# A change to a kernel

A Trainium2 kernel in Tile for eight cores. Each change is traced through the code before it is run; then its result is given, and at the end why.

## The inputs

From the reference program:

~~~python
kernel_name = 'mk_vit_tower_d1_tok_img512_r4_fbbe28'
~~~

The reference program's inputs, by name, type and shape, before any split over the cores:

~~~text
x: bfloat16 [8, 1, 128, 128]
L0_tok_W1_w: bfloat16 [128, 256]
L0_tok_W1_b: bfloat16 [128]
L0_tok_W1_sw: bfloat16 [128, 256]
L0_tok_W1_sb: bfloat16 [128]
L0_tok_W2_w: bfloat16 [128, 256]
L0_tok_W2_b: bfloat16 [128]
L0_tok_W2_sw: bfloat16 [128, 256]
L0_tok_W2_sb: bfloat16 [128]
L0_tok_W3_w: bfloat16 [128, 128]
L0_tok_W3_b: bfloat16 [128]
L0_tok_eps_in1: bfloat16 [256]
L0_tok_eps_out1: bfloat16 [128]
L0_tok_eps_in2: bfloat16 [256]
L0_tok_eps_out2: bfloat16 [128]
L0_attn_Wqkv: bfloat16 [384, 128]
L0_attn_bqkv: bfloat16 [384]
L0_attn_Wproj: bfloat16 [128, 128]
L0_attn_bproj: bfloat16 [128]
L0_ffn_ln_g: bfloat16 [128]
L0_ffn_ln_b: bfloat16 [128]
L0_ffn_wg_group: bfloat16 [128, 4]
L0_ffn_wg_inner: bfloat16 [4, 128, 8]
L0_ffn_W1: bfloat16 [4, 8, 128, 512]
L0_ffn_b1: bfloat16 [4, 8, 512]
L0_ffn_W2: bfloat16 [4, 8, 512, 128]
L0_ffn_b2: bfloat16 [4, 8, 128]
L0_ffn_gln_g: bfloat16 [4, 128]
L0_ffn_gln_b: bfloat16 [4, 128]
~~~

## The kernel

This version passes the check below.

~~~python
import math
import ml_dtypes
import numpy as np
from concourse import bass, mybir
BF = mybir.dt.bfloat16
F32 = mybir.dt.float32
A = mybir.ActivationFunctionType
OP = mybir.AluOpType
AX = mybir.AxisListType
EPS = 1e-5
EPS2 = EPS * EPS / (1 + EPS)
def input_shard_spec():
    g = ("core_a", "core_b")
    return {
        "x": (("core_a", "core_b", "hbm"), None, None, None),
        "L0_ffn_W1": (g, "hbm", None, None),
        "L0_ffn_W2": (g, "hbm", None, None),
        "L0_ffn_b1": (g, "hbm", None),
        "L0_ffn_b2": (g, "hbm", None),
    }
def _hilo(a):
    hi = a.astype(ml_dtypes.bfloat16)
    lo = (a - hi.astype(np.float64)).astype(ml_dtypes.bfloat16)
    return hi, lo
def _split3(v):
    p = []
    for _ in range(3):
        p.append(float(ml_dtypes.bfloat16(v - sum(p))))
    return p
def _order():
    return np.arange(64).reshape(16, 2, 2).transpose(1, 0, 2).reshape(64)
def _consts():
    bf = ml_dtypes.bfloat16
    pos = np.arange(64, dtype=np.float64)[:, None]
    div = np.exp(np.arange(0, 128, 2, dtype=np.float64) * (-math.log(10000.0) / 128))
    pe = np.stack([np.sin(pos * div), np.cos(pos * div)], -1).reshape(64, 128)
    pe = pe[_order()]
    h1, l1 = _hilo((pe - pe.mean(1, keepdims=True)).T)
    h2, l2 = _hilo(pe)
    c1 = np.concatenate([h1, l1, np.concatenate([h2, l2], 0)], 1).astype(bf)
    fr = 1.0 / 10000.0 ** (np.arange(0, 16, 2, dtype=np.float64) / 16)
    th = np.outer(_order().astype(np.float64), fr)
    idx = (np.arange(128) % 16) // 2
    m0 = np.arange(128) % 32 < 16
    cf = np.zeros((128, 131), np.float32)
    cf[:, 0:64] = np.cos(th)[:, idx].T
    cf[:, 64:128] = np.sin(th)[:, idx].T
    cf[:, 128] = 0.25 * m0
    cf[:, 129] = 0.25 * ~m0
    cf[:, 130] = 1.0
    return c1, cf
def kernel(tc, ins, outs):
    nc = tc.nc
    T, V, S, G, SP = nc.tensor, nc.vector, nc.scalar, nc.gpsimd, nc.sync
    out = outs[0]
    c1_d, cf_d = [nc.inline_tensor(a, name=n) for a, n in zip(_consts(), ("c1", "cf"))]
    i_ = lambda n: ins["L0_" + n]
    col = lambda d: d.rearrange("(c p) -> p c", p=128)
    with (
        tc.manual_schedule(),
        tc.sbuf_pool(name="sb", bufs=1) as pool,
        tc.psum_pool(name="ps", bufs=1) as pp,
    ):
        def after(first, then):
            tc.add_manual_dep(
                then.ins, first.ins.name,
                mybir.DependencyInfo(mybir.DependencyClass.Sync, mybir.DependencyReason.DATA), reason="early wait",
            )
        def see(*first):
            m = V.memset(sb([1, 1], F32, f"see{len(sees)}")[:], 0.0)
            sees.append(m)
            for f in first:
                after(f, m)
        sees = []
        def sb(shape, dt, name):
            return pool.tile(shape, dt, name=name)
        def mm(o, l, r, start=True, stop=True, **k):
            return T.matmul(o, l, r, start=start, stop=stop, **k)
        bc = lambda ap, n: ap.to_broadcast([128, n])
        zall = sb([128, 2, 8, 32], BF, "zall")
        wall = nc.dram_tensor("wall", [32, 2, 8, 32], BF)
        recs = [sb([128, 2, 8, 32], BF, f"rec{e}") for e in range(4)]
        every = [sb([128, 256], BF, f"every{h}") for h in range(2)]
        hct_ = pp.tile([128, 512], F32, name="hct")
        res_ = pp.tile([128, 512], F32, name="res")
        hct, res = hct_[:, 0:64], res_[0:64, 0:128]
        def bank(pl, name, tag, bufs):
            return pl.tile([128, 512], F32, name=name, tag=tag, bufs=bufs)
        xt = sb([8, 8, 256], BF, "xt")
        cc1 = sb([128, 640], BF, "cc1")
        cen, eye = cc1[:, 0:128], cc1[:, 128:256]
        cf = sb([128, 131], F32, "cf")
        w1 = sb([128, 256], BF, "w1")
        w2 = sb([128, 256], BF, "w2")
        sw1 = sb([128, 256], BF, "sw1")
        sw2 = sb([128, 256], BF, "sw2")
        eps = sb([128, 6], BF, "eps")
        bb = sb([128, 2], BF, "bb")
        sbb = sb([128, 2], BF, "sbb")
        w3 = sb([128, 128], BF, "w3")
        wqkv = sb([128, 3, 128], BF, "wqkv")
        wproj = sb([128, 128], BF, "wproj")
        bcols = sb([128, 5], BF, "bcols")
        wgi = sb([128, 4, 8], BF, "wgi")
        wgg = sb([128, 4], BF, "wgg")
        lng = sb([128, 2], BF, "lng")
        glng = sb([128, 128], BF, "glng")
        glnb = sb([128, 128], BF, "glnb")
        fw1 = sb([128, 4, 512], BF, "fw1")
        fw2 = sb([128, 4, 4, 128], BF, "fw2")
        fb1 = sb([128, 4, 4], BF, "fb1")
        fb2 = sb([128, 4], BF, "fb2")
        S.preload_act_table_set("abs_reciprocal_sqrt_and_small")
        onesb = sb([128, 128], BF, "onesb")
        V.memset(onesb[:], 1.0)
        G.dma_start(out=eps[:, 2:4], in_=col(i_("tok_eps_in2")))
        G.affine_select(
            out=eye, in_=onesb[:], pattern=[[-1, 128]], compare_op=OP.is_equal, fill=0.0, base=0, channel_multiplier=1
        )
        for k in range(2):
            G.dma_start(out=sbb[:, k : k + 1], in_=col(i_(f"tok_W{k + 1}_sb")))
            G.dma_start(out=bb[:, k : k + 1], in_=col(i_(f"tok_W{k + 1}_b")))
        G.dma_start(out=cc1[:, 384:640], in_=c1_d[:, :])
        G.dma_start(out=cf[:], in_=cf_d[:, :])
        ld = lambda o, i: SP.dma_start(out=o, in_=i)
        ld(eps[:, 4:5], col(i_("tok_eps_out1")))
        ld(eps[:, 5:6], col(i_("tok_eps_out2")))
        ld(eps[:, 0:2], col(i_("tok_eps_in1")))
        ld(xt[:].rearrange("b a (r c) -> b (a r) c", c=16), ins["x"][0, 0].rearrange("h (b c) -> b h c", c=16))
        ld(w1[:], i_("tok_W1_w")[:, :])
        ld(sw1[:], i_("tok_W1_sw")[:, :])
        ld(w2[:], i_("tok_W2_w")[:, :])
        ld(sw2[:], i_("tok_W2_sw")[:, :])
        ld(w3[:], i_("tok_W3_w")[:, :])
        ld(wqkv[:, 0:2, :], i_("attn_Wqkv")[0:256, :].rearrange("(t p) c -> p t c", p=128))
        ld(bcols[:, 1:4], col(i_("attn_bqkv")))
        ld(bcols[:, 0:1], col(i_("tok_W3_b")))
        ld(wqkv[:, 2, :], i_("attn_Wqkv")[256:384, :])
        ld(wproj[:], i_("attn_Wproj")[:, :])
        ld(fw1[:], i_("ffn_W1").rearrange("a b d h -> d (a b) h"))
        ld(bcols[:, 4:5], col(i_("attn_bproj")))
        ld(lng[:, 0:1], col(i_("ffn_ln_g")))
        ld(lng[:, 1:2], col(i_("ffn_ln_b")))
        ld(wgi[:], i_("ffn_wg_inner").rearrange("g d e -> d g e"))
        ld(wgg[:], i_("ffn_wg_group")[:, :])
        ld(fb1[:], i_("ffn_b1").rearrange("a b (p c) -> p (a b) c", c=4))
        ld(fw2[:], i_("ffn_W2").rearrange("a b (p c) d -> p (a b) c d", c=4))
        lane = ld(fb2[:], i_("ffn_b2").rearrange("a b d -> d (a b)"))
        ld(glng[:], i_("ffn_gln_g")[:, :].unsqueeze(1).to_broadcast([4, 32, 128]))
        V.memset(glnb[:], 0.0)
        ld(glnb[32:36, :], i_("ffn_gln_b")[:, :])
        pid = SP.partition_id()
        epsc = sb([128, 1], F32, "epsc")
        V.memset(epsc[:], 2.0**-60)
        epsw = sb([128, 2, 128], BF, "epsw")
        epsr = sb([128, 2], BF, "epsr")
        V.memset(epsw[:], 0.0)
        V.memset(epsr[:], 0.0)
        for k in (3, 2, 1):
            for n, v in enumerate((EPS, EPS2)):
                V.memset(epsw[0:k, n, :], _split3(v)[k - 1])
                V.memset(epsr[0:k, 1 - n : 2 - n], _split3(v)[k - 1])
        onef = sb([128, 128], BF, "onef")
        V.memset(onef[:], 1.0)
        onesd = sb([128, 128], BF, "onesd")
        V.memset(onesd[:], 1.0 / 128)
        browb = sb([64, 40], F32, "browb")
        G.memset(browb[:], 0.0)
        G.memset(browb[:, 36:40], -1e30)
        gwall = sb([128, 40], F32, "gwall")
        wt = sb([128, 128], BF, "wt")
        fr = sb([128, 128], BF, "fr")
        wtT = sb([128, 128], BF, "wtT")
        bhi, blo = sb([128, 128], BF, "bhi"), sb([128, 128], BF, "blo")
        G.memset(gwall[:], 0.0)
        vblk = sb([128, 640], BF, "vblk")
        oblk = sb([128, 640], BF, "oblk")
        G.memset(vblk[:], 0.0)
        G.memset(oblk[:], 0.0)
        def blk(tl, s2):
            v = tl[s2 * 64 : s2 * 64 + 64, :].rearrange("p (a x) -> p a x", x=320)[:, :, s2 * 32 : s2 * 32 + 288]
            return v.rearrange("p a (t y) -> p a t y", y=144)[:, :, :, 0:16]
        V.tensor_scalar(out=cen, in0=eye, scalar1=-1.0 / 128, scalar2=None, op0=OP.add)
        e2 = eye.rearrange("p (i two) -> p i two", two=2)
        p2 = cc1[:, 256:384].rearrange("p (i two) -> p i two", two=2)
        V.tensor_scalar(out=p2[:, :, 0], in0=e2[:, :, 1], scalar1=-1.0, scalar2=None, op0=OP.mult)
        V.tensor_copy(p2[:, :, 1], e2[:, :, 0])
        neye = sb([128, 128], BF, "neye")
        S.activation(neye[:], eye, A.Copy, scale=-1.0)
        eye2 = sb([128, 64], BF, "eye2")
        eyef = sb([128, 128], F32, "eyef")
        S.activation(eyef[:], eye, A.Copy)
        dms = []
        def dm(n):
            for _ in range(n):
                mm(res_[:, 128:256], eye, eye, start=not dms, skip_group_check=True)
                dms.append(1)
        pxy_cm = tc.psum_pool(name="pxy", bufs=1)
        pxy = pxy_cm.__enter__()
        pair = lambda n: pxy.tile([128, 2, 512], F32, name=n, tag="xy")
        pa_cm = tc.psum_pool(name="pa", bufs=1)
        pa = pa_cm.__enter__()
        dm(19)
        ab = sb([128, 6], F32, "ab")
        fe = sb([128, 6], F32, "fe")
        V.scalar_tensor_tensor(out=ab[:], in0=eps[:], scalar=-1.0, in1=eps[:], op0=OP.mult, op1=OP.max)
        S.activation(ab[:], ab[:], A.Abs_reciprocal_sqrt, bias=epsc[:])
        S.preload_act_table_set("mish")
        px = pair("px")[:, 0, 0:128].rearrange("p (c t) -> p c t", c=2)
        for c in range(2):
            for k in range(8):
                mm(
                    px[:, c, :].rearrange("p (h k b j) -> p k b h j", h=2, k=8, b=2)[:, k],
                    xt[:, k, c * 128 : (c + 1) * 128], eye[:8, :8].rearrange("p (b h j) -> p b h j", b=2, h=2),
                )
        xT = sb([128, 2, 64], BF, "xT")
        V.tensor_tensor(out=fe[:], in0=ab[:], in1=eps[:], op=OP.mult)
        deo = sb([128, 2, 128], BF, "deo")
        for j in range(2):
            V.tensor_scalar(out=deo[:, j, :], in0=eye, scalar1=fe[:, 4 + j : 5 + j], scalar2=None, op0=OP.mult)
        V.tensor_copy(xT[:], px)
        xe = sb([128, 2, 2, 64], BF, "xe")
        def scale_x(j):
            V.tensor_tensor(
                out=xe[:, j], in0=px, in1=fe[:, 2 * j : 2 * j + 2].unsqueeze(2).to_broadcast([128, 2, 64]), op=OP.mult
            )
        wT = sb([128, 2, 2, 2, 128], BF, "wT")
        wtile = lambda n: bank(pa, n, "w", 4)
        def tr(n, m, rh):
            d = wtile(n)[:, 0:256].rearrange("p (c h) -> p c h", c=2)
            for c in range(2):
                mm(d[:, c, :], m[:, c * 128 : (c + 1) * 128], rh)
            return d
        bn = sb([128, 2], F32, "bn")
        def bias(j):
            V.scalar_tensor_tensor(
                out=bn[:, j : j + 1], in0=sbb[:, j : j + 1], scalar=fe[:, 4 + j : 5 + j], in1=bb[:, j : j + 1],
                op0=OP.mult, op1=OP.add,
            )
        def linear(j, k, g_):
            for c in range(2):
                mm(g_, wT[:, j, k, c, :], (xe[:, j] if k else xT)[:, c, :], start=k + c == 0, stop=k + c == 2)
        d0 = tr("pw0", w1, eye)
        S.activation(wT[:, 0, 0], d0, A.Copy)
        scale_x(0)
        bias(0)
        d1 = tr("psw0", sw1, deo[:, 0, :])
        V.tensor_copy(wT[:, 0, 1], d1)
        d2 = tr("pw1", w2, eye)
        S.activation(wT[:, 1, 0], d2, A.Copy)
        scale_x(1)
        dm(1)
        d3 = tr("psw1", sw2, deo[:, 1, :])
        S.activation(wT[:, 1, 1], d3, A.Copy)
        pg0 = wtile("pg0")[:, 0:64]
        linear(0, 0, pg0)
        linear(0, 1, pg0)
        p3 = wtile("p3")
        mm(p3[:, 0:256], w3[:], cc1[:, 0:256])
        gate = sb([128, 64], F32, "gate")
        S.activation(gate[:], pg0, A.Mish, bias=bn[:, 0:1])
        bias(1)
        w3T = sb([128, 2, 128], BF, "w3T")
        S.activation(w3T[:].rearrange("p a b -> p (a b)"), p3[:, 0:256], A.Copy)
        pg1 = wtile("pg1")[:, 0:64]
        linear(1, 0, pg1)
        linear(1, 1, pg1)
        wqT = sb([128, 5, 128], BF, "wqT")
        pq = [wtile(f"pq{t}") for t in range(2)]
        for t in (1, 0):
            mm(pq[t][:, 0:256], wqkv[:, t, :], cc1[:, 128:384])
        S.activation(wqT[:, 2:4, :].rearrange("p a b -> p (a b)"), pq[1][:, 0:256], A.Copy)
        S.preload_act_table_set("abs_reciprocal_sqrt_and_small")
        seen = sb([128, 3], F32, "seen")
        V.tensor_tensor(out=seen[:, 0:1], in0=gate[:, 0:1], in1=bn[:, 1:2], op=OP.add)
        xi = sb([128, 64], BF, "xi")
        V.scalar_tensor_tensor(out=xi[:], in0=pg1, scalar=bn[:, 1:2], in1=gate[:], op0=OP.add, op1=OP.mult)
        mm(hct, eye, cc1[:, 384:448], stop=False)
        mm(hct, eye, cc1[:, 448:512], start=False, stop=False)
        pb = wtile("pb")[:, 0:6].rearrange("p (b a) -> p b a", a=2)
        for ty in range(2):
            w = cc1[:, 128 + ty * 128 : 256 + ty * 128]
            for b in range(3):
                mm(pb[:, b, ty : ty + 1], w, bcols[:, 1 + b // 2 : 2 + b // 2])
        mm(hct, cen, bc(bcols[:, 0:1], 64), start=False, stop=False)
        mm(hct, w3T[:, 0, :], xi[:], start=False)
        V.tensor_copy(wqT[:, 0:2, :].rearrange("p a b -> p (a b)"), pq[0][:, 0:256])
        pv = wtile("pv")[:, 0:64]
        mm(pv, epsw[:, 0, :], onef[:, 0:64], stop=False)
        pbm = sb([128, 3, 2], F32, "pbm")
        V.tensor_tensor(out=pbm[:], in0=pb, in1=cf[:, 128:131].unsqueeze(2).to_broadcast([128, 3, 2]), op=OP.mult)
        hs = sb([128, 64], BF, "hs")
        V.tensor_copy(hs[:], hct)
        par = sb([128, 2, 64], BF, "par")
        G.tensor_copy(par[:], cf[:, 128:130].unsqueeze(2).to_broadcast([128, 2, 64]))
        sq = sb([128, 64], BF, "sq")
        V.tensor_tensor(out=sq[:], in0=hs[:], in1=hs[:], op=OP.mult)
        V.tensor_copy(seen[:, 1:2], par[:, 0, 0:1])
        rb = sb([128, 3, 64], BF, "rb")
        rbt = sb([128, 3, 2, 64], F32, "rbt")
        G.tensor_tensor(
            out=rbt[:], in0=cf[:, 0:128].rearrange("p (k c) -> p k c", k=2).unsqueeze(1).to_broadcast([128, 3, 2, 64]),
            in1=pbm[:].unsqueeze(3).to_broadcast([128, 3, 2, 64]), op=OP.mult,
        )
        G.tensor_tensor(out=rb[:], in0=rbt[:, :, 0, :], in1=rbt[:, :, 1, :], op=OP.add)
        G.tensor_tensor(out=eye2[:], in0=eye[:, 0:64], in1=eye[:, 64:128], op=OP.add)
        for s2 in range(2):
            G.memset(blk(oblk, s2), 1.0)
        sel = sb([128, 32], BF, "sel")
        G.tensor_tensor(out=sel[:], in0=eye2[:, 0:32], in1=eye2[:, 32:64], op=OP.add)
        wt_m = None
        for t in (wt, wtT, fr, bhi, blo):
            z_ = G.memset(t[:], 0.0)
            wt_m = z_ if t is wt else wt_m
        epsq = sb([128, 128], BF, "epsq")
        G.memset(every[1][:, 0:64], 0.0)
        nil, nils = sb([128, 2], BF, "nil"), sb([128, 8, 2], BF, "nils")
        G.memset(nil[:], 0.0)
        pqk = [wtile(n)[:, 0:128].rearrange("p (b t) -> p b t", b=2) for n in ("pqq", "pqk")]
        for qk in (0, 1):
            for ty in range(2):
                mm(pqk[qk][:, ty, :], wqT[:, 2 * qk + ty, :], hs[:])
        mm(pv, onesd[:], sq[:], start=False)
        pvp = pair("pvp")
        mm(pvp[:, 0, 0:128], wqkv[:, 2, :], eye)
        mm(pvp[:, 1, 0:256], wproj[:], cc1[:, 0:256])
        dm(16)
        rsm = sb([128, 64], F32, "rsm")
        S.activation(rsm[:], pv, A.Abs_reciprocal_sqrt)
        wpT = sb([128, 2, 128], BF, "wpT")
        S.activation(wqT[:, 4, :], pvp[:, 0, 0:128], A.Copy)
        S.activation(wpT[:].rearrange("p a b -> p (a b)"), pvp[:, 1, 0:256], A.Copy)
        S.preload_act_table_set("natural_log_exp_and_others")
        rt = sb([128, 2, 2, 64], F32, "rt")
        cs = cf[:, 0:128].rearrange("p (a b) -> p a b", a=2)
        rot = sb([128, 2, 64], F32, "rot")
        for qk in (0, 1):
            V.tensor_tensor(out=rt[:, qk], in0=pqk[qk], in1=cs, op=OP.mult)
        rots = [
            V.tensor_tensor(out=rot[:, qk, :], in0=rt[:, qk, 0, :], in1=rt[:, qk, 1, :], op=OP.add) for qk in (0, 1)
        ]
        see(rots[0])
        kr = sb([128, 64], BF, "kr")
        qr = sb([128, 64], BF, "qr")
        qm = sb([128, 2, 64], BF, "qm")
        for qk, t in enumerate((qr, kr)):
            V.tensor_tensor(out=t[:], in0=rot[:, qk, :], in1=rsm[:], op=OP.mult)
        V.tensor_tensor(out=qm[:], in0=qr[:].unsqueeze(1).to_broadcast([128, 2, 64]), in1=par[:], op=OP.mult)
        aT = sb([128, 2, 64], BF, "aT")
        V.tensor_tensor(
            out=aT[:], in0=hs[:].unsqueeze(1).to_broadcast([128, 2, 64]),
            in1=rsm[:].unsqueeze(1).to_broadcast([128, 2, 64]), op=OP.mult,
        )
        pa_cm.__exit__(None, None, None)
        pb_cm = tc.psum_pool(name="pb", bufs=1, reuse_waits="tile")
        pbp = pb_cm.__enter__()
        PS = pbp.tile([128, 4, 512], F32, name="PS")
        PT = pair("PT")
        qs = [rb[:, 0:2, :].rearrange("p a b -> p (a b)"), qm[:].rearrange("p a b -> p (a b)")]
        ks = [rb[:, 2, :], kr[:]]
        pn = lambda s: PS[:, s, 0:64]
        pt = lambda s: PT[(s % 2) * 64 : (s % 2) * 64 + 64, s // 2, 0:128]
        rows = lambda s: slice(32 * s, 32 * s + 32)
        terms = ((0, 0), (0, 1), (1, 1), (1, 0))
        for n, (a, b) in enumerate(terms):
            for s in range(4):
                mm(pn(s), qs[a][rows(s), :], ks[b][rows(s), :], start=n == 0, stop=n == 3, tile_position=(32 * s, 0))
        mx = sb([128, 4], BF, "mx")
        V.reduce_max(out=mx[:], in_=PS[:, :, 0:64], axis=AX.X)
        for n, (a, b) in enumerate(terms):
            for s in range(4):
                mm(
                    pt(s), ks[b][rows(s), :], qs[a][rows(s), :], start=n == 0, stop=False,
                    tile_position=(32 * s, 64 * (s % 2)),
                )
        pvv = hct_[:, 128:256]
        mm(pvv, aT[:].rearrange("p a b -> p (a b)"), wqT[:, 4, :], start=False, skip_group_check=True)
        dm(2)
        for s in range(4):
            mm(pt(s), mx[:, s : s + 1].to_broadcast([128, 64]), neye[:], start=False, tile_position=(0, 64 * (s % 2)))
        for s2 in range(2):
            src = pvv[s2 * 64 : s2 * 64 + 64, :].rearrange("p (a x t d) -> p a x t d", a=2, x=2, t=2)[:, :, s2]
            V.tensor_copy(blk(vblk, s2), src)
        pT = sb([128, 2, 2, 64], BF, "pT")
        cols = (slice(0, 32), slice(32, 64))
        for c in cols:
            S.activation(pT[:, :, :, c], PT[:, :, 0:128].rearrange("p a (t q) -> p a t q", t=2)[:, :, :, c], A.Exp)
        S.preload_act_table_set("abs_reciprocal_sqrt_and_small")
        mm(res, eye2[:], cc1[:, 512:640], stop=False)
        for b in (0, 4):
            mm(res, bc(bcols[:, b : b + 1], 64), eye, start=False, stop=False)
        pb1 = res_[:, 256:272]
        w1v = fw1[:].rearrange("p e (h c) -> p e c h", c=4)
        b1q = [(e, c) for e in range(4) for c in range(4)]
        def b1mm(n):
            for _ in range(n):
                e, c = b1q.pop(0)
                mm(pb1[:, e * 4 + c : e * 4 + c + 1], w1v[:, e, c, :], lng[:, 1:2], start=False, skip_group_check=True)
        b1mm(7)
        pb_cm.__exit__(None, None, None)
        pd_cm = tc.psum_pool(name="pd", bufs=1, reuse_waits="tile")
        pd = pd_cm.__enter__()
        za, oa, pbr, hb_ = [bank(pd, n, n, 1) for n in ("za", "oa", "pbr", "hctb")]
        zo = pair("zo")
        pz, po = (za[:, 0:32], zo[:, 0, 0:32]), (oa[:, 0:32], zo[:, 1, 0:32])
        hab = [hct[:, 0:32], hb_[:, 0:32]]
        pvn, pv2 = za[0:64, 64:66], [oa[:, 64:96], pbr[:, 64:96]]
        for n, c in enumerate(cols):
            for o, bl in ((pz, oblk), (po, vblk)):
                for j in range(4):
                    o_mm = mm(o[n], bl[:, j * 128 : (j + 1) * 128], pT[:, j // 2, j % 2, c], start=j == 0, stop=j == 3)
        gsc = sb([128, 1], F32, "gsc")
        V.tensor_scalar(out=gsc[:], in0=lng[:, 0:1], scalar1=(1 + EPS) ** -0.5, scalar2=None, op0=OP.mult)
        V.tensor_copy(gwall[:, 32:36], wgg[:])
        V.tensor_scalar(
            out=gwall[:, 0:32], in0=wgi[:].rearrange("p a b -> p (a b)"), scalar1=gsc[:], scalar2=None, op0=OP.mult
        )
        rz = sb([128, 64], F32, "rz")
        for z, c in zip(pz, cols):
            V.reciprocal(out=rz[:, c], in_=z)
        see(o_mm)
        oT = sb([128, 64], BF, "oT")
        for o, c in zip(po, cols):
            V.tensor_tensor(out=oT[:, c], in0=o, in1=rz[:, c], op=OP.mult)
        mm(pv2[1], epsw[:, 1, :], onef[:, 0:32])
        mm(hab[1], eye, cc1[:, 416:448])
        for l, r in ((eye, cc1[:, 480:512]), (cen, bc(bcols[:, 0:1], 32)), (w3T[:, 0, :], xi[:, 32:64])):
            mm(hab[1], l, r, start=False, skip_group_check=True)
        for h in hab:
            mm(h, cen, bc(bcols[:, 4:5], 32), start=False, skip_group_check=True)
            mm(h, wpT[:, 0, :], bc(bcols[:, 3:4], 32), start=False, skip_group_check=True)
        mm(res, bc(bcols[:, 3:4], 64), wpT[:, 1, :], start=False, stop=False)
        mm(res, xi[:], w3T[:, 1, :], start=False, stop=False)
        pbr = pbr[0:64, 0:32]
        mm(pbr, bc(lng[:, 1:2], 64), wgi[:].rearrange("p a b -> p (a b)"), start=False, skip_group_check=True)
        V.tensor_copy(browb[:, 0:32], pbr)
        b1mm(4)
        for h, c in zip(hab, cols):
            mm(h, wpT[:, 0, :], oT[:, c], start=False, skip_group_check=True)
        mm(res, oT[:], wpT[:, 1, :], start=False)
        mm(pvn, onef[:, 0:64], epsr[:], stop=False)
        mm(pv2[0], epsw[:, 1, :], onef[:, 0:32])
        sq2 = sb([128, 64], BF, "sq2")
        for h, c in zip(hab, cols):
            S.activation(sq2[:, c], h, A.Square)
        hs2 = sb([128, 64], F32, "hs2")
        hg = sb([128, 64], F32, "hg")
        gained = lambda h, c: V.tensor_scalar(out=hg[:, c], in0=h, scalar1=gsc[:], scalar2=None, op0=OP.mult)
        hgi = [gained(hab[0], cols[0])]
        V.tensor_copy(hs2[:, cols[0]], hab[0])
        S.activation(hs2[:, cols[1]], hab[1], A.Copy)
        hgi.append(gained(hab[1], cols[1]))
        for p, c in zip(pv2, cols):
            mm(p, onesd[:], sq2[:, c], start=False, skip_group_check=True)
        mm(pvn, sq2[:], onesd[:, 0:2], start=False)
        r2 = sb([128, 64], F32, "r2")
        rn = sb([64, 2], F32, "rn")
        for p, c in zip(pv2, cols):
            S.activation(r2[:, c], p, A.Abs_reciprocal_sqrt)
        rni = S.activation(rn[:], pvn, A.Abs_reciprocal_sqrt)
        base = sb([64, 128], F32, "base")
        S.activation(base[:], res, A.Copy)
        S.preload_act_table_set("natural_log_exp_and_others")
        pd_cm.__exit__(None, None, None)
        pxy_cm.__exit__(None, None, None)
        pc_cm = tc.psum_pool(name="pc", bufs=1, reuse_waits="tile")
        pc = pc_cm.__enter__()
        hbank = lambda n: bank(pc, n, "h", 3)
        ybank = lambda n: bank(pc, n, "y", 3)
        first = [hbank(f"ph0{c}")[:] for c in range(3)] + [hct_[:]]
        plr = ybank("plr")[0:64, 0:40]
        mm(plr, hs2[:], gwall[:])
        pfr_ = ybank("pfr")
        pfr = pfr_[0:64, 0:128]
        mm(pfr, hs2[:], eyef[:])
        zT = sb([128, 64], BF, "zT")
        see(hgi[0])
        pieces = ((0, 16), (16, 32), (32, 64))
        for lo, hi in pieces:
            V.tensor_tensor(out=zT[:, lo:hi], in0=hg[:, lo:hi], in1=r2[:, lo:hi], op=OP.mult)
        G.tensor_copy(sb([128, 2], F32, "fence0")[:], bcols[:, 1:3])
        with tc.collective(
            replica_groups=[list(range(8))],
            shared_outs=[zall[:], wall[:, :, :, :], ] + [r[:] for r in recs + every + [nils]],
            sems=11,
        ) as cc:
            lnbf = sb([128, 1], F32, "lnbf")
            zb = sb([128, 64], BF, "zb")
            mm(first[0][0:64, 0:16], every[1][:, 0:64], zT[:, 8:24])
            b1mm(5)
            inc0 = cc.remote_dma_broadcast_einops(
                nils[:], nil[:], remote_sem=cc.sems[0], local_sem=cc.sems[10], repeat="R p f -> S p R f"
            )
            for n, (lo, hi) in enumerate(pieces):
                part = zall[:, lo // 32, :, lo % 32 : lo % 32 + hi - lo]
                inc = cc.remote_dma_broadcast_einops(part, zT[:, lo:hi], remote_sem=cc.sems[n], local_sem=cc.sems[10], repeat="R p f -> S p R f")
                cc.wait_inc(cc.sems[n], inc + inc0, acquire=[part] + [nils[:]] * (n == 0))
                inc0 = 0
            G.tensor_copy(bhi[0:64, :], base[:])
            G.tensor_tensor(out=blo[0:64, :], in0=base[:], in1=bhi[0:64, :], op=OP.subtract)
            G.tensor_copy(lnbf[:], lng[:, 1:2])
            G.tensor_scalar(out=zb[:], in0=zT[:], scalar1=lnbf[:], scalar2=None, op0=OP.add)
            G.memset(epsq[:], 0.0)
            for k in (3, 2, 1):
                G.memset(epsq[0:k, :], _split3(math.sqrt(128 * EPS))[k - 1])
            lg = sb([64, 5, 8], F32, "lg")
            see(rni)
            lgf = lg[:].rearrange("p a b -> p (a b)")
            V.scalar_tensor_tensor(
                out=lgf[:, 0:32], in0=plr[:, 0:32], scalar=rn[:, 0:1], in1=browb[:, 0:32], op0=OP.mult, op1=OP.add
            )
            V.scalar_tensor_tensor(
                out=lgf[:, 32:40], in0=plr[:, 32:40], scalar=rn[:, 1:2], in1=browb[:, 32:40], op0=OP.mult, op1=OP.add
            )
            m8 = sb([64, 5, 8], F32, "m8")
            for i in range(5):
                V.max(out=m8[:, i, :], in_=lg[:, i, :])
            fb1f = sb([128, 4, 4], F32, "fb1f")
            V.tensor_tensor(out=fb1f[:], in0=pb1.rearrange("p (e c) -> p e c", e=4), in1=fb1[:], op=OP.add)
            dl = sb([64, 45], F32, "dl")
            V.tensor_tensor(
                out=dl[:, 0:40].rearrange("p (a b) -> p a b", a=5), in0=lg[:], in1=m8[:, :, 0:1].to_broadcast([64, 5, 8]),
                op=OP.subtract,
            )
            V.tensor_tensor(out=dl[:, 40:45], in0=m8[:, :, 1], in1=m8[:, :, 0], op=OP.subtract)
            ex = sb([64, 45], F32, "ex")
            S.activation(ex[:], dl[:], A.Exp)
            mk = sb([64, 5, 8], F32, "mk")
            mki = V.tensor_tensor(out=mk[:], in0=lg[:], in1=m8[:, :, 1:2].to_broadcast([64, 5, 8]), op=OP.is_ge)
            after(wt_m, mki)
            fb2f = sb([128, 4], F32, "fb2f")
            V.tensor_copy(fb2f[:], fb2[:])
            sm = sb([64, 5], F32, "sm")
            V.tensor_scalar(out=sm[:], in0=ex[:, 40:45], scalar1=1.0, scalar2=None, op0=OP.add)
            V.tensor_tensor(out=mk[:], in0=ex[:, 0:40].rearrange("p (a b) -> p a b", a=5), in1=mk[:], op=OP.mult)
            V.reciprocal(out=sm[:], in_=sm[:])
            V.tensor_tensor(out=wt[0:64, 0:40].rearrange("p (a b) -> p a b", a=5), in0=mk[:], in1=sm[:].unsqueeze(2).to_broadcast([64, 5, 8]), op=OP.mult)
            zf = zall[:].rearrange("p h a b -> p (h a b)")
            iwb = sb([128, 4, 512], BF, "iwb")
            hb = [[sb([128, 512], BF, f"h{e}_{c}") for c in range(4)] for e in range(4)]
            ys = {}
            ses = []
            se3 = []
            nh = [4]
            def hnext(n):
                nh[0] += 1
                b = {4: hct_, 0: res_}.get(nh[0] % 5)
                return (hbank(n) if b is None else b)[:]
            def up_mm(ph, e, c):
                mm(ph, w1v[:, e, c, :], zf)
            def up_act(ph, e, c, on_act):
                if on_act:
                    S.activation(hb[e][c][:], ph, A.Relu, bias=fb1f[:, e, c : c + 1])
                else:
                    V.tensor_scalar(
                        out=hb[e][c][:], in0=ph, scalar1=fb1f[:, e, c : c + 1], scalar2=0.0, op0=OP.add, op1=OP.max
                    )
            def up(e, c, on_act):
                ph = hnext(f"ph{e}{c}")
                up_mm(ph, e, c)
                up_act(ph, e, c, on_act)
            def down(e, cs, half=None):
                if e not in ys:
                    if e < 2:
                        ys[e] = [(ybank(f"py{e}")[:], 0, 512)]
                    else:
                        ys[e] = [(ybank(f"py{e}{h}")[:, 0:256], 256 * h, 256 * h + 256) for h in range(2)]
                for y, lo, hi in ys[e] if half is None else ys[e][half : half + 1]:
                    for c in cs:
                        mm(y, fw2[:, e, c, :], hb[e][c][:, lo:hi], start=c == 0, stop=c == 3)
            def send(e):
                se = sb([128, 2, 8, 32], BF, f"se{e}")
                ses.append(se)
                for h, (y, lo, hi) in enumerate(ys[e]):
                    last_se = V.scalar_tensor_tensor(
                        out=se[:].rearrange("p h a b -> p (h a b)")[:, lo:hi], in0=y, scalar=fb2f[:, e : e + 1],
                        in1=iwb[:, e, lo:hi], op0=OP.add, op1=OP.mult,
                    )
                    if e == 3:
                        se3.append(last_se)
                        inc = cc.remote_dma_broadcast_einops(
                            recs[e][:, h], se[:, h], remote_sem=cc.sems[6 + h], local_sem=cc.sems[10], rearrange="R p S f -> S p R f"
                        )
                        cc.wait_inc(cc.sems[6 + h], inc, acquire=[recs[e][:, h]])
                if e < 3:
                    inc = cc.remote_dma_broadcast_einops(
                        recs[e][:], se[:], remote_sem=cc.sems[4 + e // 2], local_sem=cc.sems[10], rearrange="R p h S f -> S p h R f"
                    )
                    if e == 0:
                        return inc
                    first_inc = (inc0, [recs[0][:]]) if e == 1 else (0, [])
                    cc.wait_inc(cc.sems[4 + e // 2], inc + first_inc[0], acquire=first_inc[1] + [recs[e][:]])
            for lo, hi in pieces:
                for c in range(2):
                    mm(
                        first[c].rearrange("p (h r t) -> p h r t", h=2, r=8)[:, lo // 32, :, lo % 32 : lo % 32 + hi - lo],
                        w1v[:, 0, c, :], zall[:, lo // 32, :, lo % 32 : lo % 32 + hi - lo],
                    )
            for c in range(2, 4):
                up_mm(first[c], 0, c)
            for c in range(2):
                up_act(first[c], 0, c, True)
            ph10 = hnext("ph10")
            up_mm(ph10, 1, 0)
            ys[0] = [(ybank("py0")[:], 0, 512)]
            ph11 = ybank("ph11")[:]
            up_mm(ph11, 1, 1)
            down(0, [0])
            pwt = pfr_[:, 128:192]
            mm(pwt, wt[:], eye[:, :64])
            up_act(first[2], 0, 2, False)
            V.tensor_copy(wtT[:, 0:64], pwt)
            inc = cc.remote_dma_broadcast_einops(
                wall[:, :, :, :], wtT[0:32, 0:64].rearrange("p (h f) -> p h f", h=2), remote_sem=cc.sems[3], local_sem=cc.sems[10],
                repeat="R p h f -> S p h R f",
            )
            cc.wait_inc(cc.sems[3], inc, acquire=[wall[:, :, :, :]])
            for e in range(4):
                iw = SP.dma_start(
                    out=iwb[:, e, :],
                    in_=wall[bass.ds(pid * 4 + e, 1), :, :, :].rearrange("e h r t -> e (h r t)").to_broadcast([128, 512]),
                )
            after(lane, iw)
            up_act(first[3], 0, 3, False)
            up_act(ph10, 1, 0, True)
            for c in range(1, 4):
                ahead = (1, c + 1) if c < 3 else (2, 0)
                ph = hnext("ph%d%d" % ahead)
                up_mm(ph, *ahead)
                if c == 1:
                    up_act(ph11, 1, c, True)
                down(0, [c])
                up_act(ph, *ahead, c == 2)
                if c == 1:
                    S.activation(fr[0:64, :], pfr, A.Copy, scale=rn[:, 1:2])
            for c in range(1, 4):
                down(1, [c - 1])
                up(2, c, True)
            down(1, [3])
            inc0 = send(0)
            up(3, 0, True)
            down(2, [0], 0)
            send(1)
            up(3, 1, False)
            up(3, 2, True)
            up(3, 3, True)
            S.preload_act_table_set("abs_reciprocal_sqrt_and_small")
            down(2, range(1, 4), 0)
            down(2, range(4), 1)
            send(2)
            for h in range(2):
                down(3, range(4), h)
            send(3)
            halves = range(2)
            quad = lambda g: slice(32 * g, 32 * g + 32)
            pye = [hbank(f"pyc{h}")[:, 0:129] for h in halves]
            py = [p[:, 0:128] for p in pye]
            for h in halves:
                mm(pye[h][:, 128:129], epsq[:], onef[:, 0:1])
            pgc = hbank("pgc")[:, 0:2]
            for h in halves:
                for g in range(4):
                    mm(pgc[quad(g), h : h + 1], eye[:, quad(h)], wt[:, 32 + g : 33 + g], tile_position=(0, 32 * g))
            gcol = sb([128, 2], F32, "gcol")
            S.activation(gcol[:], pgc, A.Copy)
            selg = sb([128, 2, 32], F32, "selg")
            for h in halves:
                for g in range(4):
                    mm(
                        py[h][quad(g), :], zb[:, quad(h)], cen, start=False, stop=False, tile_position=(0, 32 * g),
                        skip_group_check=True,
                    )
            def add(e, h):
                for r in range(2):
                    for g in range(4):
                        last = mm(
                            py[h][quad(g), :], recs[e][:, h, 2 * g + r, :], cen, start=False, stop=e == 3 and r == 1,
                            tile_position=(0, 32 * g), skip_group_check=True,
                        )
                return last
            def base_mm(*terms):
                for l, r in terms:
                    for h in halves:
                        mm(pf[h], l[:, quad(h)], r[:], start=r is bhi, stop=False, tile_position=(0, 32 * h))
            sqj = sb([128, 2, 129], BF, "sqj")
            vs = sb([128, 2], F32, "vs")
            r3 = sb([128, 2], F32, "r3")
            yg = sb([128, 2, 128], BF, "yg")
            selr = sb([128, 2, 32], BF, "selr")
            pf = [hct_[0:32, 0:128], res_[32:64, 0:128]]
            fin = [sb([64, 128], BF, f"fin{h}") for h in halves]
            for h in halves:
                V.tensor_scalar(out=selg[:, h, :], in0=sel[:], scalar1=gcol[:, h : h + 1], scalar2=None, op0=OP.mult)
            for e, h in ((0, 0), (1, 0), (0, 1), (1, 1), (2, 0), (3, 0), (2, 1)):
                m = add(e, h)
                if (e, h) == (2, 0):
                    after(se3[0], m)
            after(se3[1], m)
            add(3, 1)
            base_mm((eye, bhi), (eye, blo), (eye, fr), (wtT, glnb))
            for h in halves:
                S.activation(sqj[:, h, :], pye[h], A.Square, accum_out=vs[:, h : h + 1])
                S.activation(r3[:, h : h + 1], vs[:, h : h + 1], A.Abs_reciprocal_sqrt, scale=1.0 / 128)
                V.tensor_tensor(out=yg[:, h, :], in0=py[h], in1=glng[:], op=OP.mult)
                V.tensor_tensor(
                    out=selr[:, h, :], in0=selg[:, h, :], in1=r3[:, h : h + 1].to_broadcast([128, 32]), op=OP.mult
                )
            for h in halves:
                rows = slice(32 * h, 32 * h + 32)
                mm(pf[h], selr[:, h, :], yg[:, h, :], start=False, tile_position=(0, 32 * h))
                if h == 0:
                    V.tensor_copy(fin[h][rows, :], pf[h])
                else:
                    fin1 = S.activation(fin[h][rows, :], pf[h], A.Copy)
                inc = cc.remote_dma_broadcast_einops(
                    every[h][:], fin[h][rows, :], remote_sem=cc.sems[8 + h], local_sem=cc.sems[10], repeat="R (q j) f -> S (R q) (j f)",
                    sizes={"j": 2},
                )
                cc.wait_inc(cc.sems[8 + h], inc, acquire=[every[h][:]])
            cc.wait_inc(
                cc.sems[10], len(cc.triggers) * nc.gpsimd.remote_dma_broadcast_local_sem_inc,
                acquire_for_writing=[nil[:], zT[:], wtT[:]] + [t[:] for t in ses + fin], block_collective=True,
            )
            flat = out[:, :, :].flatten().rearrange("(p f) -> p f", p=128)
            for h in halves:
                st = SP.dma_start(out=flat[:, 256 * h : 256 * h + 256], in_=every[h][:])
                if h == 0:
                    after(fin1, st)
        pc_cm.__exit__(None, None, None)
~~~

## The check

Each version is built for the chip and then run in the instruction-level simulator with its race detector on. The run must end, and the outputs must be finite and agree with the reference within bounds. A version can fail by a data race, a semaphore race, a deadlock, NaN or inf, wrong values, a read of memory that it has not written, or a refusal by the build. The simulator fills memory that was never written with NaN and refuses most reads of bytes that still belong to an earlier tile. Tile gives a tile its slot at its first write; tiles of one tag take their slots in the order in which the code first writes them, while other ready work may be reordered; a deadlock over slots is found when the kernel is built.

## Change 1, to the kernel above

~~~diff
--- before.py
+++ after.py
@@ -401,8 +401,8 @@
         pd_cm = tc.psum_pool(name="pd", bufs=1, reuse_waits="tile")
         pd = pd_cm.__enter__()
         za, oa, pbr, hb_ = [bank(pd, n, n, 1) for n in ("za", "oa", "pbr", "hctb")]
-        zo = pair("zo")
-        pz, po = (za[:, 0:32], zo[:, 0, 0:32]), (oa[:, 0:32], zo[:, 1, 0:32])
+        zb_, ob_ = [bank(pd, n, n, 1) for n in ("zb_", "ob_")]
+        pz, po = (za[:, 0:32], zb_[:, 0:32]), (oa[:, 0:32], ob_[:, 0:32])
         hab = [hct[:, 0:32], hb_[:, 0:32]]
         pvn, pv2 = za[0:64, 64:66], [oa[:, 64:96], pbr[:, 64:96]]
         for n, c in enumerate(cols):
~~~

### Trace

1. The diff has one hunk. `zo = pair("zo")`, a third user of tag "xy" in pool `pxy` (shape [128, 2, 512] F32), is removed. Two tiles `zb_` and `ob_` are added in pool `pd`, each through `bank(pd, n, n, 1)`: shape [128, 512] F32, its own tag, one buffer. `pz[1]` moves from `zo[:, 0, 0:32]` to `zb_[:, 0:32]`, and `po[1]` from `zo[:, 1, 0:32]` to `ob_[:, 0:32]`. No semaphore, index or shape of a view changes.

2. The new names come first. `zb_, ob_` are bound from a two-element list, so the unpacking is right. The later SBUF tile `zb = sb([128, 64], BF, "zb")` is a different Python name and has a different tile name. `hb_` keeps its own entry. Nothing else reads `zo` after the hunk: its only uses were in the `pz, po` line. This place closes on names.

3. Who writes the new bytes before they are read? The loop `for n, c in enumerate(cols): for o, bl in ((pz, oblk), (po, vblk)):` issues, for n=0, four matmuls to `za[:, 0:32]` and then four to `oa[:, 0:32]`. For n=1 it issues four to `zb_[:, 0:32]` and four to `ob_[:, 0:32]`, with `start=j == 0`. The readers are `V.reciprocal(out=rz[:, c], in_=z)` and the `oT` product. Each reads columns 0:32, which the matmuls have written in full on 128 partitions. The operands are legal: a matmul writes fp32 to one bank, and VectorE reads one PSUM tensor per instruction. This place closes.

4. Is there room for the two tiles? One [128, 512] F32 tile is 512 x 4 = 2048 bytes per partition, exactly one bank. The Trainium skill's PSUM page gives 8 banks of 2 KiB per partition, 16 KiB in all. Which pools are open at the hunk needs listing.

5. Pool `ps` (`pp`) holds `hct_` and `res_`, each [128, 512] F32: 2 banks, open for the whole kernel. Pool `pxy` was entered by `pxy_cm.__enter__()` with tag "xy" and one buffer of [128, 2, 512] F32, which is 1024 x 4 = 4096 bytes: 2 banks. Its tiles up to here are `px`, `pvp` and `PT`, so the tag exists and has its full size without `zo`.

6. When does `pxy` close? The line is `pxy_cm.__exit__(None, None, None)`, directly after `pd_cm.__exit__(None, None, None)`, far below the hunk. So `pxy` stays open for all of `pd`'s life, and dropping `zo` does not return its two banks.

7. The earlier phases fit as follows. With `pa` open: ps 2 + pxy 2 + tag "w" with `bufs` 4 = 8 banks. With `pbp` open: 2 + 2 + `PS` [128, 4, 512] = 4 banks, again 8. Both phases fill PSUM exactly. `pb_cm.__exit__` comes before `pd` is entered, so its 4 banks are free for `pd`.

8. Pool `pd` before the change had tags za, oa, pbr, hctb: 4 banks, total 2 + 2 + 4 = 8. After the change the tags are za, oa, pbr, hctb, zb_, ob_, one bank each: 6 banks. The total is 2 + 2 + 6 = 10 banks, or 20480 bytes per partition against 16384. That is over by 4096 bytes.

9. Could two of the six share a bank? Each tag is distinct because `bank(pd, n, n, 1)` passes `n` as the tag, and without `offset=` tiles share slots only under one tag. Padding of PSUM tiles to a bank leaves no smaller packing, and each tile already is a full bank. `reuse_waits="tile"` on the pool names waits on reused space; it adds no capacity. Could `zb_` and `ob_` wait for another slot to free instead, giving a deadlock? They have their own tags with one slot each, so there is no earlier holder to wait for; the shortage is one of space in the pool.

10. Remaining places: `pvn` in `za[0:64, 64:66]`, and `pv2` in `oa` and `pbr`, are untouched. The later `pc` pool has tags "h" 3 and "y" 3 plus `ps` 2 = 8 banks and opens after both exits, so it is unaffected.

11. Weighing: the data flow of the new operands is sound, and the only fault is capacity. Ten banks are asked of eight while `pxy` is still open. It is met during allocation, before any simulation, on every schedule. The forecast is that the build refuses the kernel for lack of PSUM space.

Verdict before the run: the build refuses it (chance of passing: 3 in 100).

### Result

The version was refused by the build.

~~~text
ValueError: Not enough space for pool "pd" with 12 kb per partition, max_allocated=0 in MemoryType.PSUM. There was 4 banks left
Pool allocated at kernel.py:459
~~~

## Trying a fix

Step 8 found this: the message's 12 kb for pool "pd" is its six banks, and "4 banks left" is eight less `ps` and the open `pxy`. A repair can supply two banks; `pxy` is last used through `PT`, so it can close before `pd` opens.

~~~diff
--- before.py
+++ after.py
@@ -399,4 +399,5 @@
         b1mm(7)
         pb_cm.__exit__(None, None, None)
+        pxy_cm.__exit__(None, None, None)
         pd_cm = tc.psum_pool(name="pd", bufs=1, reuse_waits="tile")
         pd = pd_cm.__enter__()
@@ -463,5 +464,4 @@
         S.preload_act_table_set("natural_log_exp_and_others")
         pd_cm.__exit__(None, None, None)
-        pxy_cm.__exit__(None, None, None)
         pc_cm = tc.psum_pool(name="pc", bufs=1, reuse_waits="tile")
         pc = pc_cm.__enter__()
~~~

With `pxy` closed after `pb`, `ps` 2 plus `pd` 6 is 8 banks, and `pc` later takes the same six. The last reads of `PT` are the two Exp activations, before the exit. The new risk is reuse: a tile of `pd` may lie over `PT` while the second Exp still reads it. `reuse_waits="tile"` should hold that write back, and the Exp needs nothing written later, so no cycle arises. A pass is likely. Chance of passing: 91 in 100.

The patched version passed the check.

The patched version passed the check; it was not run on a chip. The patch cures the fault and keeps both new tiles. The run tested both hunks together and confirms that the six banks fit. It does not show where each tile of `pd` lies. If `za` lies over `PT`, its first matmuls must wait for the second Exp, though they read only columns 0:32 of `pT`; that overlap is then given up.

## Why change 1 failed

The rule is capacity: the pools open at one time must fit in the 8 banks of 2 KiB per partition that the Trainium skill's PSUM page gives. Before the change the second-half results lay in `zo`, which reused the one buffer of tag "xy", so they asked for no bank beyond those `pxy` already held. Removing `zo` alone freed nothing; its removal made an earlier close of `pxy` possible.

On a chip. The build refuses this version, so no program exists and nothing reaches a chip.

The trace in hindsight. The forecast was right. Step 8 decided it: "6 banks. The total is 2 + 2 + 6 = 10 banks", with step 6 showing that `pxy` stays open through `pd`. One phrase is false. Step 1 calls `zo` "a third user of tag "xy""; `px`, `pvp` and `PT` come first, so it is the fourth, and step 5 itself lists those three. The verdict does not depend on it. Step 9's doubt, refusal for space or a deadlock over slots, is settled by the message, which names pool space. The data flow of the new views, closed in step 3, ran in the patched version and passed.

To carry over. When a change gives a PSUM pool new one-buffer tags, add up the banks of every pool still open at that point, and count nothing as freed by dropping a tile whose tag other tiles already size, unless its pool is also closed.
